# A change to a kernel

A Trainium2 kernel in Tile for eight cores. Each change is traced through the code before it is run; then its result is given, and at the end why.

## The inputs

From the reference program:

~~~python
kernel_name = 'mk_cond_resid_d4_seqx_r4_a94a6c'
~~~

The reference program's inputs, by name, type and shape, before any split over the cores:

~~~text
x: bfloat16 [4, 512, 256]
cond_8: bfloat16 [4, 8]
L0_cond_skill_gate: bfloat16 [8, 256, 1024]
L0_cond_skill_up: bfloat16 [8, 256, 1024]
L0_cond_skill_down: bfloat16 [8, 1024, 256]
L0_cond_shared_gate: bfloat16 [256, 1024]
L0_cond_shared_up: bfloat16 [256, 1024]
L0_cond_shared_down: bfloat16 [1024, 256]
L1_cond_W_up: bfloat16 [8, 512, 256]
L1_cond_b_up: bfloat16 [8, 512]
L1_cond_W_gate: bfloat16 [8, 512, 256]
L1_cond_b_gate: bfloat16 [8, 512]
L1_cond_W_down: bfloat16 [8, 256, 512]
L1_cond_b_down: bfloat16 [8, 256]
L2_cond_weight: bfloat16 [8, 256, 256]
L2_cond_mask: bfloat16 [256, 256]
L2_cond_bias: bfloat16 [256]
L3_cond_W_base: bfloat16 [256, 256]
L3_cond_b_base: bfloat16 [256]
L3_cond_As: bfloat16 [8, 16, 256]
L3_cond_Bs: bfloat16 [8, 256, 16]
~~~

## The kernel

This version passes the check below.

~~~python
import concourse.bass as bass
import concourse.tile as tile
from concourse import mybir
from concourse.libnrt import PhysicalAddress, get_dma_mask_from_physical, logical_to_physical_core_id
from concourse.masks import make_identity
BF16 = mybir.dt.bfloat16
F32 = mybir.dt.float32
U32 = mybir.dt.uint32
ACT = mybir.ActivationFunctionType
ALU = mybir.AluOpType
ENG = mybir.EngineType
P = 128
def input_shard_spec():
    return {
        "x": (("core_a", "core_b"), "hbm", None),
        "cond_8": (("core_a", "core_b"), None),
    }
def kernel(tc, ins, outs):
    nc = tc.nc
    out = outs[0]
    x = ins["x"]
    cond = ins["cond_8"]
    out_rows = out[:, :, :].rearrange("b (h t p) d -> t p (b h) d", h=2, t=2, p=P)
    with (
        tc.tile_pool(name="const", bufs=1) as cp,
        tc.tile_pool(name="wts", bufs=1) as wp,
        tc.tile_pool(name="work", bufs=4) as kp,
        tc.tile_pool(name="psgu", bufs=4, space=bass.MemoryType.PSUM) as pgu,
        tc.tile_pool(name="psacc", bufs=1, space=bass.MemoryType.PSUM) as pacc,
        tc.tile_pool(name="psmisc", bufs=3, space=bass.MemoryType.PSUM) as pm,
    ):
        every = [cp.tile([P, 8, 256], BF16, name=f"every{t}") for t in range(2)]
        mine = [cp.tile([P, 256], BF16, name=f"mine{t}") for t in range(2)]
        ident = cp.tile([P, P], BF16, name="ident")
        warm = cp.tile([P, P], BF16, name="warm")
        nc.vector.memset(warm[:], 0.0)
        make_identity(nc, ident[:])
        pick = cp.tile([P, 8], F32, name="pick")
        nc.gpsimd.memset(pick[:], 1.0)
        nc.gpsimd.affine_select(out=pick[:], in_=pick[:], compare_op=ALU.is_ge, fill=0.0, base=0, pattern=[[-16, 8]], channel_multiplier=1)
        nc.gpsimd.affine_select(out=pick[:], in_=pick[:], compare_op=ALU.is_ge, fill=0.0, base=15, pattern=[[16, 8]], channel_multiplier=-1)
        with tc.manual_schedule(engines={ENG.PE, ENG.DVE, ENG.Activation, ENG.SP}):
            xs = cp.tile([P, 2, 256], BF16, name="xs")
            nc.sync.dma_start(out=xs[:], in_=x[0, :, :].rearrange("(t p) d -> p t d", p=P))
            cbc = cp.tile([P, 8], BF16, name="cbc")
            def view(src, e):
                if e is None:
                    return src[:, :].rearrange("(k p) i -> p k i", p=P)
                return src[bass.ds(e, 1), :, :].rearrange("e (k p) i -> p (e k) i", p=P)
            def load(dst, a):
                nc.sync.dma_start(out=dst, in_=a)
            W = []
            for m in range(3):
                W.append((wp.tile([P, 2, 1024], BF16, name=f"wg{m}"), wp.tile([P, 2, 1024], BF16, name=f"wu{m}"), wp.tile([P, 8, 256], BF16, name=f"wd{m}")))
            def load_mlp(m, e, srcs, lo, hi):
                g, u, d = W[m]
                sg, su, sd = srcs
                load(g[:, :, lo * P:hi * P], view(sg, e)[:, :, lo * P:hi * P])
                load(u[:, :, lo * P:hi * P], view(su, e)[:, :, lo * P:hi * P])
                load(d[:, lo:hi], view(sd, e)[:, lo:hi])
            def load_gu(m, e, srcs, lo, hi):
                for j in range(2):
                    load(W[m][j][:, :, lo * P:hi * P], view(srcs[j], e)[:, :, lo * P:hi * P])
            shared = (ins["L0_cond_shared_gate"], ins["L0_cond_shared_up"], ins["L0_cond_shared_down"])
            skill = (ins["L0_cond_skill_gate"], ins["L0_cond_skill_up"], ins["L0_cond_skill_down"])
            load_gu(0, None, shared, 0, 2)
            load(cbc[:], cond[0:1, :].to_broadcast([P, 8]))
            load(W[0][2][:, 0:2], view(shared[2], None)[:, 0:2])
            for lo, hi in ((2, 5), (5, 8)):
                load_mlp(0, None, shared, lo, hi)
            dum = cp.tile([P, 2], F32, name="dum")
            nc.scalar.activation(out=dum[:], in_=warm[:, 0:2], func=ACT.Gelu_apprx_tanh)
            pw0 = pgu.tile([P, 2, 2, P], F32, name="gu")
            def warm_up(n):
                for _ in range(n):
                    nc.tensor.matmul(pw0[:, 0, 0], lhsT=warm[:], rhs=warm[:], start=True, stop=True)
            warm_up(18)
            xT = cp.tile([P, 2, 256], BF16, name="xT")
            for k in range(2):
                pt = pm.tile([P, 256], BF16, name="pm")
                for t in range(2):
                    nc.tensor.transpose(pt[:, t * P:(t + 1) * P], xs[:, t, k * P:(k + 1) * P], ident[:])
                if k == 0:
                    nc.vector.tensor_copy(out=xT[:, k], in_=pt[:])
                else:
                    nc.scalar.activation(out=xT[:, k], in_=pt[:], func=ACT.Copy)
            warm_up(3)
            cf = cp.tile([P, 8], F32, name="cf")
            nc.vector.tensor_copy(out=cf[:], in_=cbc[:])
            top = cp.tile([P, 8], F32, name="top")
            idx = cp.tile([P, 8], U32, name="idx")
            nc.vector.max(out=top[:], in_=cf[:])
            nc.vector.max_index(out=idx[:], in_max=top[:], in_values=cf[:])
            wx = cp.tile([P, 2], F32, name="wx")
            dl = cp.tile([P, 2], F32, name="dl")
            nc.vector.tensor_tensor(out=dl[:, 0:1], in0=top[:, 0:1], in1=top[:, 1:2], op=ALU.subtract)
            nc.scalar.activation(out=dl[:, 1:2], in_=dl[:, 0:1], func=ACT.Tanh, scale=0.5)
            nc.vector.tensor_scalar(out=wx[:, 0:1], in0=dl[:, 1:2], scalar1=0.5, scalar2=0.5, op0=ALU.mult, op1=ALU.add)
            nc.vector.tensor_scalar(out=wx[:, 1:2], in0=dl[:, 1:2], scalar1=-0.5, scalar2=0.5, op0=ALU.mult, op1=ALU.add)
            e1 = nc.sync.value_load(idx[0:1, 0:1], min_val=0, max_val=7)
            e2 = nc.sync.value_load(idx[0:1, 1:2], min_val=0, max_val=7)
            w2 = wp.tile([P, 8, 2, 256], BF16, name="w2")
            def load_w2(q):
                load(w2[:, 2 * q:2 * q + 2], ins["L2_cond_weight"][2 * q:2 * q + 2, :, :].rearrange("g (k p) t -> p g k t", p=P))
            load_gu(1, e1, skill, 0, 4)
            load(W[1][2][:], view(skill[2], e1))
            load_gu(1, e1, skill, 4, 8)
            load_w2(0)
            load_w2(1)
            brow = wp.tile([12, P], BF16, name="brow")
            load(brow[0:4, :], ins["L1_cond_b_up"][bass.ds(e1, 1), :].rearrange("e (k p) -> (e k) p", p=P))
            load(brow[4:8, :], ins["L1_cond_b_gate"][bass.ds(e1, 1), :].rearrange("e (k p) -> (e k) p", p=P))
            load_gu(2, e2, skill, 0, 4)
            load(brow[8:10, :], ins["L1_cond_b_down"][bass.ds(e1, 1), :].rearrange("e (k p) -> (e k) p", p=P))
            load(brow[10:12, :], ins["L2_cond_bias"][:].rearrange("(k p) -> k p", p=P))
            Bl = wp.tile([P, 8, 2, 16], BF16, name="Bl")
            load(Bl[:].rearrange("p e j r -> p e (j r)"), ins["L3_cond_Bs"][:, :, :].rearrange("e (p j) r -> p e (j r)", j=2))
            Bs = wp.tile([P, 2, 8, 16], BF16, name="Bs")
            nc.gpsimd.tensor_copy(out=Bs[:].rearrange("p j e r -> p e j r"), in_=Bl[:])
            load(W[2][2][:, 0:4], view(skill[2], e2)[:, 0:4])
            wb = wp.tile([P, 2, 256], BF16, name="wb")
            load(wb[:], view(ins["L3_cond_W_base"], None))
            for k in range(2):
                nc.gpsimd.tensor_tensor(out=wb[:, k, k * P:(k + 1) * P], in0=wb[:, k, k * P:(k + 1) * P], in1=ident[:], op=ALU.add)
            As = wp.tile([P, 256], BF16, name="As")
            load(As[:], ins["L3_cond_As"][:, :, :].rearrange("e r c -> (e r) c"))
            load_w2(2)
            load_gu(2, e2, skill, 4, 6)
            load_w2(3)
            load_gu(2, e2, skill, 6, 8)
            for i in (4, 6):
                load(W[2][2][:, i:i + 2], view(skill[2], e2)[:, i:i + 2])
            wup = wp.tile([P, 4, 256], BF16, name="wup")
            load(wup[:], view(ins["L1_cond_W_up"], e1))
            mk = wp.tile([P, 2, 256], BF16, name="mk")
            load(mk[:], view(ins["L2_cond_mask"], None))
            wgt = wp.tile([P, 4, 256], BF16, name="wgt")
            for h in range(2):
                load(wgt[:, 2 * h:2 * h + 2], view(ins["L1_cond_W_gate"], e1)[:, 2 * h:2 * h + 2])
            wdn = wp.tile([P, 2, 512], BF16, name="wdn")
            load(wdn[:], view(ins["L1_cond_W_down"], e1))
            b3 = wp.tile([P, 256], BF16, name="b3")
            load(b3[:], ins["L3_cond_b_base"][:].rearrange("(o d) -> o d", o=1).to_broadcast([P, 256]))
            pid = nc.sync.partition_id()
            for t in range(2):
                nc.gpsimd.memset(every[t][:], 0.0)
            acc = pacc.tile([P, 2, 256], F32, name="acc")
            wsc = [None, wx[:, 0:1], wx[:, 1:2]]
            tiles = [(m, i) for m in range(3) for i in range(8)]
            def gate_up(m, i):
                ps = pgu.tile([P, 2, 256], F32, name="gu")
                for j in range(2):
                    for k in range(2):
                        nc.tensor.matmul(ps[:, j], lhsT=W[m][j][:, k, i * P:(i + 1) * P], rhs=xT[:, k], start=(k == 0), stop=(k == 1))
                ge = kp.tile([P, 256], F32, name="ge")
                nc.scalar.activation(out=ge[:], in_=ps[:, 0], func=ACT.Gelu_apprx_tanh)
                hd = kp.tile([P, 256], BF16, name="hd")
                if m == 0:
                    nc.vector.tensor_tensor(out=hd[:], in0=ge[:], in1=ps[:, 1], op=ALU.mult)
                else:
                    nc.vector.scalar_tensor_tensor(out=hd[:], in0=ge[:], scalar=wsc[m], in1=ps[:, 1], op0=ALU.mult, op1=ALU.mult)
                return m, i, hd
            def down(m, i, hd):
                for k in range(2):
                    nc.tensor.matmul(acc[:, k], lhsT=W[m][2][:, i, k * P:(k + 1) * P], rhs=hd[:],
                                     start=(m, i, k) == (0, 0, 0), stop=(m, i, k) == (2, 7, 1), skip_group_check=True)
            wacc = cp.tile([P, 2, 256], F32, name="wacc")
            wacp = cp.tile([P, 2, 256], F32, name="wacp")
            w2b = cp.tile([P, 2, 256], BF16, name="w2b")
            def w_dve(g):
                if g == 0:
                    nc.vector.tensor_scalar(out=wacc[:], in0=w2[:, g], scalar1=cf[:, g:g + 1], scalar2=None, op0=ALU.mult)
                else:
                    nc.vector.scalar_tensor_tensor(out=wacc[:], in0=w2[:, g], scalar=cf[:, g:g + 1], in1=wacc[:], op0=ALU.mult, op1=ALU.add)
            def w_pool(g):
                if g == 3:
                    nc.scalar.activation(out=wacp[:], in_=w2[:, g], func=ACT.Copy, scale=cf[:, g:g + 1])
                else:
                    wy = kp.tile([P, 2, 256], F32, name="wy", bufs=2)
                    nc.scalar.activation(out=wy[:], in_=w2[:, g], func=ACT.Copy, scale=cf[:, g:g + 1])
                    nc.gpsimd.tensor_tensor(out=wacp[:], in0=wacp[:], in1=wy[:], op=ALU.add)
            def w_merge():
                nc.gpsimd.tensor_tensor(out=wacc[:], in0=wacc[:], in1=wacp[:], op=ALU.add)
            def w_mask():
                nc.gpsimd.tensor_tensor(out=w2b[:], in0=wacc[:], in1=mk[:], op=ALU.mult)
            BsT = cp.tile([P, 256], BF16, name="BsT")
            P3 = cp.tile([P, 2, 256], BF16, name="P3")
            c2 = cp.tile([P, 1], F32, name="c2")
            cpick = cp.tile([P, 8], F32, name="cpick")
            def p3_scale():
                nc.vector.scalar_tensor_tensor(out=cpick[:], in0=cf[:], scalar=2.0, in1=pick[:], op0=ALU.mult, op1=ALU.mult, accum_out=c2[:])
            def p3_lora():
                pbs = pm.tile([P, 256], BF16, name="pm")
                for j in range(2):
                    nc.tensor.transpose(pbs[:, j * P:(j + 1) * P], Bs[:, j].rearrange("p e r -> p (e r)"), ident[:])
                nc.vector.tensor_scalar(out=BsT[:], in0=pbs[:].rearrange("q (j p) -> q p j", j=2), scalar1=c2[:], scalar2=None, op0=ALU.mult)
            def p3_half(c):
                pp = pm.tile([P, 256], F32, name="pm")
                for o in range(2):
                    nc.tensor.matmul(pp[:, o * P:(o + 1) * P], lhsT=wb[:, o, c * P:(c + 1) * P], rhs=ident[:], start=(o == 0), stop=False, skip_group_check=True)
                nc.tensor.matmul(pp[:], lhsT=As[:, c * P:(c + 1) * P], rhs=BsT[:], start=False, stop=True, skip_group_check=True)
                if c == 0:
                    nc.vector.tensor_copy(out=P3[:, c], in_=pp[:])
                else:
                    nc.scalar.activation(out=P3[:, c], in_=pp[:], func=ACT.Copy)
            A = cp.tile([P, 2, 256], BF16, name="A")
            def a_half(t):
                pa = pm.tile([P, 256], F32, name="pm")
                for o in range(2):
                    nc.tensor.matmul(pa[:], lhsT=w2b[:, o, t * P:(t + 1) * P], rhs=P3[:, o], start=(o == 0), stop=(o == 1))
                nc.vector.tensor_tensor(out=A[:, t], in0=pa[:], in1=P3[:, t], op=ALU.add)
            WA = cp.tile([P, 4, 256], BF16, name="WA")
            def wa_quarter(h):
                pw = pm.tile([P, 256], F32, name="pm")
                for k in range(2):
                    nc.tensor.matmul(pw[:], lhsT=wdn[:, k, h * P:(h + 1) * P], rhs=A[:, k], start=(k == 0), stop=(k == 1))
                nc.scalar.activation(out=WA[:, h], in_=pw[:], func=ACT.Copy)
            uT = cp.tile([P, 2, 512], BF16, name="uT")
            gT = cp.tile([P, 2, 512], BF16, name="gT")
            def flip(dst, src, k, pool=pm, name="pm"):
                pt = pool.tile([P, 512], BF16, name=name)
                for h in range(4):
                    nc.tensor.transpose(pt[:, h * P:(h + 1) * P], src[:, h, k * P:(k + 1) * P], ident[:])
                def evac(eng):
                    if eng is nc.vector:
                        eng.tensor_copy(out=dst[:, k], in_=pt[:])
                    else:
                        eng.activation(out=dst[:, k], in_=pt[:], func=ACT.Copy)
                return evac
            bcol = cp.tile([P, 12], F32, name="bcol")
            bb16 = cp.tile([P, 2], BF16, name="bb16")
            bias = cp.tile([P, 256], F32, name="bias")
            def bias_cols():
                pb = pm.tile([P, 256], BF16, name="pm")
                nc.tensor.transpose(pb[:, 0:12], brow[:], ident[0:12, 0:12])
                nc.vector.tensor_copy(out=bcol[:], in_=pb[:, 0:12])
                nc.vector.tensor_copy(out=bb16[:], in_=bcol[:, 10:12])
            def bias_row():
                pbi = pgu.tile([P, 256], F32, name="gu")
                for o in range(2):
                    nc.tensor.matmul(pbi[:], lhsT=bb16[:, o:o + 1].to_broadcast([P, P]), rhs=P3[:, o], start=(o == 0), stop=(o == 1))
                return pbi
            def bias_out(pbi):
                nc.vector.tensor_tensor(out=bias[:], in0=pbi[:], in1=b3[:], op=ALU.add)
            side = {
                (1, 4): [lambda: w_dve(0)], (1, 6): [lambda: w_dve(1)], (1, 7): [lambda: w_pool(3)],
                (2, 0): [lambda: w_dve(2), p3_scale], (2, 1): [p3_lora], (2, 2): [lambda: w_dve(4), lambda: w_pool(5)], (2, 3): [lambda: p3_half(0)],
                (2, 4): [lambda: w_pool(7)], (2, 5): [lambda: w_dve(6), w_merge, lambda: p3_half(1)],
            }
            pend = []
            for tile_ in tiles:
                pend.append(gate_up(*tile_))
                for f in side.get(tile_, []):
                    f()
                if len(pend) > 2:
                    down(*pend.pop(0))
            flip(uT, wup, 0)(nc.vector)
            flip(uT, wup, 1)(nc.scalar)
            nc.scalar.activation(out=dum[:], in_=warm[:, 0:2], func=ACT.Silu)
            down(*pend.pop(0))
            down(*pend.pop(0))
            x1 = cp.tile([P, 2, 2, P], BF16, name="x1")
            x1b = cp.tile([P, 2, 2, P], BF16, name="x1b")
            def x1_of(t):
                nc.vector.tensor_tensor(out=x1[:, t], in0=acc[:, :, t * P:(t + 1) * P], in1=xT[:, :, t * P:(t + 1) * P], op=ALU.add)
            def x1b_of(t):
                for k in range(2):
                    nc.gpsimd.tensor_tensor(out=x1b[:, t, k], in0=x1[:, t, k], in1=bcol[:, 8 + k:9 + k].to_broadcast([P, P]), op=ALU.add)
            x1_of(0)
            bias_cols()
            gt = [flip(gT, wgt, k, pgu, "gu") for k in range(2)]
            gt[0](nc.vector)
            x1_of(1)
            gt[1](nc.vector)
            w_mask()
            x1b_of(0)
            x1b_of(1)
            def proj(ww, t, hs, n):
                ps = pgu.tile([P, n, P], F32, name="gu")
                for a, h in enumerate(hs):
                    for k in range(2):
                        nc.tensor.matmul(ps[:, a], lhsT=ww[:, k, h * P:(h + 1) * P], rhs=x1[:, t, k], start=(k == 0), stop=(k == 1))
                return [(t, h, ps[:, a]) for a, h in enumerate(hs)]
            si = {}
            hid = {}
            def silu(todo):
                for t, h, ps in todo:
                    si[t, h] = kp.tile([P, P], F32, name="si")
                    nc.scalar.activation(out=si[t, h][:], in_=ps, func=ACT.Silu, bias=bcol[:, h:h + 1])
            def gated(todo):
                for t, h, ps in todo:
                    hid[t, h] = kp.tile([P, P], BF16, name="hh", bufs=8)
                    nc.vector.scalar_tensor_tensor(out=hid[t, h][:], in0=ps, scalar=bcol[:, 4 + h:5 + h], in1=si[t, h][:], op0=ALU.add, op1=ALU.mult)
            def final(t, cols):
                po = [pm.tile([P, 256], F32, name="pm") for _ in cols]
                for p, c in zip(po, cols):
                    for k in range(2):
                        nc.tensor.matmul(p[:, c], lhsT=x1b[:, t, k], rhs=A[:, k, c], start=(k == 0), stop=False)
                for p, c in zip(po, cols):
                    for h in range(4):
                        nc.tensor.matmul(p[:, c], lhsT=hid[t, h][:], rhs=WA[:, h, c], start=False, stop=(h == 3))
                    nc.vector.tensor_tensor(out=mine[t][:, c], in0=p[:, c], in1=bias[:, c], op=ALU.add)
            halves = [[slice(0, 256)], [slice(0, P), slice(P, 256)]]
            silu(proj(uT, 0, range(4), 4))
            a_half(0)
            a_half(1)
            todo = proj(gT, 0, range(4), 4)
            bias_out(bias_row())
            gated(todo)
            for h in range(4):
                wa_quarter(h)
            silu(proj(uT, 1, (0, 1), 2))
            gated(proj(gT, 1, (0,), 1))
            final(0, halves[0])
            silu(proj(uT, 1, (2, 3), 2))
            gated(proj(gT, 1, (1,), 1))
            gated(proj(gT, 1, (2, 3), 2))
            final(1, halves[1])
        groups = [(t, lo, hi) for t in range(2) for lo, hi in ((1, 4), (4, 8))]
        with tc.collective(replica_groups=[list(range(8))], shared_outs=[every[0][:], every[1][:]], sems=4) as cc:
            for arm in tc.SwitchCoreId([ENG.Pool], n=256):
                r = arm.logical % 8
                chip = [logical_to_physical_core_id(arm.logical - r + s, arm.node_id_4) for s in range(8)]
                root = PhysicalAddress.from_phys(chip[0], node_id=arm.node_id_4)
                masks = [get_dma_mask_from_physical(c, chip[0]) for c in chip]
                if r == 0:
                    cc.wait_entry_barrier(synchronizes=[every[0][:], every[1][:]])
                for n, (t, lo, hi) in enumerate(groups):
                    if lo <= r < hi:
                        for c in halves[t]:
                            cc.remote_dma(every[t][:, r, c], mine[t][:, c], remote_sem=cc.sems[n], pid=root.pnc, routing_id=root.rid, dma_engine_mask=masks[r])
                    elif r == 0:
                        cc.wait_inc(cc.sems[n], len(halves[t]) * sum(m.bit_count() for m in masks[lo:hi]), acquire=[every[t][:, lo:hi]])
        with tc.manual_schedule(engines={ENG.SP, ENG.Activation}):
            nc.scalar.dma_start(out=out_rows[0][:, 0], in_=mine[0][:])
            for n, (t, lo, hi) in enumerate(groups):
                if n == 2:
                    nc.sync.dma_start(out=out_rows[1][:, 0], in_=mine[1][:])
                nc.sync.dma_start(out=out_rows[t][:, lo:hi], in_=every[t][:, lo:hi], cond=pid == 0)
~~~

## The check

Each version is built for the chip and then run in the instruction-level simulator with its race detector on. The run must end, and the outputs must be finite and agree with the reference within bounds. A version can fail by a data race, a semaphore race, a deadlock, NaN or inf, wrong values, a read of memory that it has not written, or a refusal by the build. The simulator fills memory that was never written with NaN and refuses most reads of bytes that still belong to an earlier tile. Tile gives a tile its slot at its first write; tiles of one tag take their slots in the order in which the code first writes them, while other ready work may be reordered; a deadlock over slots is found when the kernel is built.

## Change 1, to the kernel above

~~~diff
--- before.py
+++ after.py
@@ -14,6 +14,9 @@
     return {
         "x": (("core_a", "core_b"), "hbm", None),
         "cond_8": (("core_a", "core_b"), None),
+        "L3_cond_W_base": ("hbm", None),
+        "L3_cond_Bs": (None, "hbm", None),
+        "L3_cond_b_base": ("hbm",),
     }
 def kernel(tc, ins, outs):
     nc = tc.nc
@@ -31,6 +34,7 @@
     ):
         every = [cp.tile([P, 8, 256], BF16, name=f"every{t}") for t in range(2)]
         mine = [cp.tile([P, 256], BF16, name=f"mine{t}") for t in range(2)]
+        AW = cp.tile([P, 2, 7, P], BF16, name="AW")
         ident = cp.tile([P, P], BF16, name="ident")
         warm = cp.tile([P, P], BF16, name="warm")
         nc.vector.memset(warm[:], 0.0)
@@ -39,6 +43,7 @@
         nc.gpsimd.memset(pick[:], 1.0)
         nc.gpsimd.affine_select(out=pick[:], in_=pick[:], compare_op=ALU.is_ge, fill=0.0, base=0, pattern=[[-16, 8]], channel_multiplier=1)
         nc.gpsimd.affine_select(out=pick[:], in_=pick[:], compare_op=ALU.is_ge, fill=0.0, base=15, pattern=[[16, 8]], channel_multiplier=-1)
+        half = nc.gpsimd.partition_id() % 2
         with tc.manual_schedule(engines={ENG.PE, ENG.DVE, ENG.Activation, ENG.SP}):
             xs = cp.tile([P, 2, 256], BF16, name="xs")
             nc.sync.dma_start(out=xs[:], in_=x[0, :, :].rearrange("(t p) d -> p t d", p=P))
@@ -111,36 +116,36 @@
             load(brow[0:4, :], ins["L1_cond_b_up"][bass.ds(e1, 1), :].rearrange("e (k p) -> (e k) p", p=P))
             load(brow[4:8, :], ins["L1_cond_b_gate"][bass.ds(e1, 1), :].rearrange("e (k p) -> (e k) p", p=P))
             load_gu(2, e2, skill, 0, 4)
-            load(brow[8:10, :], ins["L1_cond_b_down"][bass.ds(e1, 1), :].rearrange("e (k p) -> (e k) p", p=P))
-            load(brow[10:12, :], ins["L2_cond_bias"][:].rearrange("(k p) -> k p", p=P))
-            Bl = wp.tile([P, 8, 2, 16], BF16, name="Bl")
+            load(brow[0:4, :], ins["L1_cond_b_up"][bass.ds(e1, 1), :].rearrange("e (k p) -> (e k) p", p=P))
+            load(brow[4:8, :], ins["L1_cond_b_gate"][bass.ds(e1, 1), :].rearrange("e (k p) -> (e k) p", p=P))
+            Bl = wp.tile([64, 8, 2, 16], BF16, name="Bl")
             load(Bl[:].rearrange("p e j r -> p e (j r)"), ins["L3_cond_Bs"][:, :, :].rearrange("e (p j) r -> p e (j r)", j=2))
-            Bs = wp.tile([P, 2, 8, 16], BF16, name="Bs")
+            Bs = wp.tile([64, 2, 8, 16], BF16, name="Bs")
             nc.gpsimd.tensor_copy(out=Bs[:].rearrange("p j e r -> p e j r"), in_=Bl[:])
+            load_w2(2)
             load(W[2][2][:, 0:4], view(skill[2], e2)[:, 0:4])
-            wb = wp.tile([P, 2, 256], BF16, name="wb")
-            load(wb[:], view(ins["L3_cond_W_base"], None))
-            for k in range(2):
-                nc.gpsimd.tensor_tensor(out=wb[:, k, k * P:(k + 1) * P], in0=wb[:, k, k * P:(k + 1) * P], in1=ident[:], op=ALU.add)
+            wb = wp.tile([P, 256], BF16, name="wb")
+            load(wb[:], ins["L3_cond_W_base"][:, :])
+            own = wb[:, bass.ds(half * P, P)]
+            nc.gpsimd.tensor_tensor(out=own, in0=own, in1=ident[:], op=ALU.add)
             As = wp.tile([P, 256], BF16, name="As")
             load(As[:], ins["L3_cond_As"][:, :, :].rearrange("e r c -> (e r) c"))
-            load_w2(2)
+            load_w2(3)
+            mk = wp.tile([P, 2, 256], BF16, name="mk")
+            load(mk[:], view(ins["L2_cond_mask"], None))
             load_gu(2, e2, skill, 4, 6)
-            load_w2(3)
             load_gu(2, e2, skill, 6, 8)
             for i in (4, 6):
                 load(W[2][2][:, i:i + 2], view(skill[2], e2)[:, i:i + 2])
+            b3 = wp.tile([P, P], BF16, name="b3")
+            load(b3[:], ins["L3_cond_b_base"][:].rearrange("(o d) -> o d", o=1).to_broadcast([P, P]))
             wup = wp.tile([P, 4, 256], BF16, name="wup")
             load(wup[:], view(ins["L1_cond_W_up"], e1))
-            mk = wp.tile([P, 2, 256], BF16, name="mk")
-            load(mk[:], view(ins["L2_cond_mask"], None))
+            wdn = wp.tile([P, 2, 512], BF16, name="wdn")
+            load(wdn[:], view(ins["L1_cond_W_down"], e1))
             wgt = wp.tile([P, 4, 256], BF16, name="wgt")
             for h in range(2):
                 load(wgt[:, 2 * h:2 * h + 2], view(ins["L1_cond_W_gate"], e1)[:, 2 * h:2 * h + 2])
-            wdn = wp.tile([P, 2, 512], BF16, name="wdn")
-            load(wdn[:], view(ins["L1_cond_W_down"], e1))
-            b3 = wp.tile([P, 256], BF16, name="b3")
-            load(b3[:], ins["L3_cond_b_base"][:].rearrange("(o d) -> o d", o=1).to_broadcast([P, 256]))
             pid = nc.sync.partition_id()
             for t in range(2):
                 nc.gpsimd.memset(every[t][:], 0.0)
@@ -183,38 +188,41 @@
                 nc.gpsimd.tensor_tensor(out=wacc[:], in0=wacc[:], in1=wacp[:], op=ALU.add)
             def w_mask():
                 nc.gpsimd.tensor_tensor(out=w2b[:], in0=wacc[:], in1=mk[:], op=ALU.mult)
-            BsT = cp.tile([P, 256], BF16, name="BsT")
-            P3 = cp.tile([P, 2, 256], BF16, name="P3")
+            BsT = cp.tile([P, P], BF16, name="BsT")
+            P3 = cp.tile([P, 2, P], BF16, name="P3")
             c2 = cp.tile([P, 1], F32, name="c2")
             cpick = cp.tile([P, 8], F32, name="cpick")
             def p3_scale():
                 nc.vector.scalar_tensor_tensor(out=cpick[:], in0=cf[:], scalar=2.0, in1=pick[:], op0=ALU.mult, op1=ALU.mult, accum_out=c2[:])
             def p3_lora():
-                pbs = pm.tile([P, 256], BF16, name="pm")
+                pbs = pm.tile([P, P], BF16, name="pm")
                 for j in range(2):
-                    nc.tensor.transpose(pbs[:, j * P:(j + 1) * P], Bs[:, j].rearrange("p e r -> p (e r)"), ident[:])
-                nc.vector.tensor_scalar(out=BsT[:], in0=pbs[:].rearrange("q (j p) -> q p j", j=2), scalar1=c2[:], scalar2=None, op0=ALU.mult)
-            def p3_half(c):
-                pp = pm.tile([P, 256], F32, name="pm")
+                    nc.tensor.transpose(pbs[:, j * 64:(j + 1) * 64], Bs[:, j].rearrange("p e r -> p (e r)"), ident[0:64, 0:64])
+                nc.vector.tensor_scalar(out=BsT[:].rearrange("q (p j) -> q p j", j=2), in0=pbs[:].rearrange("q (j p) -> q p j", j=2), scalar1=c2[:], scalar2=None, op0=ALU.mult)
+            def p3_own():
+                pp = pm.tile([P, 2, P], F32, name="pm")
+                for c in range(2):
+                    nc.tensor.matmul(pp[:, c], lhsT=wb[:, c * P:(c + 1) * P], rhs=ident[:], start=True, stop=False)
+                    nc.tensor.matmul(pp[:, c], lhsT=As[:, c * P:(c + 1) * P], rhs=BsT[:], start=False, stop=True)
+                nc.scalar.activation(out=P3[:], in_=pp[:], func=ACT.Copy)
+            def bias_row():
+                p = pm.tile([P, P], F32, name="pm")
                 for o in range(2):
-                    nc.tensor.matmul(pp[:, o * P:(o + 1) * P], lhsT=wb[:, o, c * P:(c + 1) * P], rhs=ident[:], start=(o == 0), stop=False, skip_group_check=True)
-                nc.tensor.matmul(pp[:], lhsT=As[:, c * P:(c + 1) * P], rhs=BsT[:], start=False, stop=True, skip_group_check=True)
-                if c == 0:
-                    nc.vector.tensor_copy(out=P3[:, c], in_=pp[:])
-                else:
-                    nc.scalar.activation(out=P3[:, c], in_=pp[:], func=ACT.Copy)
-            A = cp.tile([P, 2, 256], BF16, name="A")
-            def a_half(t):
-                pa = pm.tile([P, 256], F32, name="pm")
-                for o in range(2):
-                    nc.tensor.matmul(pa[:], lhsT=w2b[:, o, t * P:(t + 1) * P], rhs=P3[:, o], start=(o == 0), stop=(o == 1))
-                nc.vector.tensor_tensor(out=A[:, t], in0=pa[:], in1=P3[:, t], op=ALU.add)
-            WA = cp.tile([P, 4, 256], BF16, name="WA")
-            def wa_quarter(h):
-                pw = pm.tile([P, 256], F32, name="pm")
-                for k in range(2):
-                    nc.tensor.matmul(pw[:], lhsT=wdn[:, k, h * P:(h + 1) * P], rhs=A[:, k], start=(k == 0), stop=(k == 1))
-                nc.scalar.activation(out=WA[:, h], in_=pw[:], func=ACT.Copy)
+                    nc.tensor.matmul(p[:], lhsT=bb16[:, o:o + 1].to_broadcast([P, P]), rhs=P3[:, o], start=(o == 0), stop=False)
+                nc.tensor.matmul(p[:], lhsT=ident[:], rhs=b3[:], start=False, stop=True)
+                nc.scalar.activation(out=AW[:, 0, 6], in_=p[:], func=ACT.Copy)
+            def a_own():
+                pa = pm.tile([P, 2, P], F32, name="pm")
+                for t in range(2):
+                    for o in range(2):
+                        nc.tensor.matmul(pa[:, t], lhsT=w2b[:, o, t * P:(t + 1) * P], rhs=P3[:, o], start=(o == 0), stop=(o == 1))
+                nc.vector.tensor_tensor(out=AW[:, 0, 0:2], in0=pa[:], in1=P3[:], op=ALU.add)
+            def wa_own():
+                pw = pm.tile([P, 4, P], F32, name="pm")
+                for h in range(4):
+                    for k in range(2):
+                        nc.tensor.matmul(pw[:, h], lhsT=wdn[:, k, h * P:(h + 1) * P], rhs=AW[:, 0, k], start=(k == 0), stop=(k == 1))
+                return pw
             uT = cp.tile([P, 2, 512], BF16, name="uT")
             gT = cp.tile([P, 2, 512], BF16, name="gT")
             def flip(dst, src, k, pool=pm, name="pm"):
@@ -229,23 +237,15 @@
                 return evac
             bcol = cp.tile([P, 12], F32, name="bcol")
             bb16 = cp.tile([P, 2], BF16, name="bb16")
-            bias = cp.tile([P, 256], F32, name="bias")
             def bias_cols():
                 pb = pm.tile([P, 256], BF16, name="pm")
                 nc.tensor.transpose(pb[:, 0:12], brow[:], ident[0:12, 0:12])
                 nc.vector.tensor_copy(out=bcol[:], in_=pb[:, 0:12])
                 nc.vector.tensor_copy(out=bb16[:], in_=bcol[:, 10:12])
-            def bias_row():
-                pbi = pgu.tile([P, 256], F32, name="gu")
-                for o in range(2):
-                    nc.tensor.matmul(pbi[:], lhsT=bb16[:, o:o + 1].to_broadcast([P, P]), rhs=P3[:, o], start=(o == 0), stop=(o == 1))
-                return pbi
-            def bias_out(pbi):
-                nc.vector.tensor_tensor(out=bias[:], in0=pbi[:], in1=b3[:], op=ALU.add)
             side = {
-                (1, 4): [lambda: w_dve(0)], (1, 6): [lambda: w_dve(1)], (1, 7): [lambda: w_pool(3)],
-                (2, 0): [lambda: w_dve(2), p3_scale], (2, 1): [p3_lora], (2, 2): [lambda: w_dve(4), lambda: w_pool(5)], (2, 3): [lambda: p3_half(0)],
-                (2, 4): [lambda: w_pool(7)], (2, 5): [lambda: w_dve(6), w_merge, lambda: p3_half(1)],
+                (1, 3): [lambda: w_dve(0)], (1, 5): [lambda: w_dve(1), lambda: w_pool(3)], (1, 7): [lambda: w_dve(2)],
+                (2, 0): [p3_scale], (2, 1): [lambda: w_pool(5), lambda: w_dve(4), bias_cols], (2, 2): [lambda: w_pool(7), p3_lora],
+                (2, 3): [lambda: w_dve(6), w_merge, p3_own], (2, 5): [w_mask, bias_row],
             }
             pend = []
             for tile_ in tiles:
@@ -254,10 +254,11 @@
                     f()
                 if len(pend) > 2:
                     down(*pend.pop(0))
-            flip(uT, wup, 0)(nc.vector)
+            flip(uT, wup, 0)(nc.scalar)
             flip(uT, wup, 1)(nc.scalar)
             nc.scalar.activation(out=dum[:], in_=warm[:, 0:2], func=ACT.Silu)
             down(*pend.pop(0))
+            a_own()
             down(*pend.pop(0))
             x1 = cp.tile([P, 2, 2, P], BF16, name="x1")
             x1b = cp.tile([P, 2, 2, P], BF16, name="x1b")
@@ -267,70 +268,82 @@
                 for k in range(2):
                     nc.gpsimd.tensor_tensor(out=x1b[:, t, k], in0=x1[:, t, k], in1=bcol[:, 8 + k:9 + k].to_broadcast([P, P]), op=ALU.add)
             x1_of(0)
-            bias_cols()
-            gt = [flip(gT, wgt, k, pgu, "gu") for k in range(2)]
-            gt[0](nc.vector)
             x1_of(1)
-            gt[1](nc.vector)
-            w_mask()
+            nc.vector.tensor_copy(out=AW[:, 0, 2:6], in_=wa_own()[:])
             x1b_of(0)
-            x1b_of(1)
-            def proj(ww, t, hs, n):
-                ps = pgu.tile([P, n, P], F32, name="gu")
-                for a, h in enumerate(hs):
-                    for k in range(2):
-                        nc.tensor.matmul(ps[:, a], lhsT=ww[:, k, h * P:(h + 1) * P], rhs=x1[:, t, k], start=(k == 0), stop=(k == 1))
-                return [(t, h, ps[:, a]) for a, h in enumerate(hs)]
-            si = {}
-            hid = {}
-            def silu(todo):
-                for t, h, ps in todo:
-                    si[t, h] = kp.tile([P, P], F32, name="si")
-                    nc.scalar.activation(out=si[t, h][:], in_=ps, func=ACT.Silu, bias=bcol[:, h:h + 1])
-            def gated(todo):
-                for t, h, ps in todo:
-                    hid[t, h] = kp.tile([P, P], BF16, name="hh", bufs=8)
-                    nc.vector.scalar_tensor_tensor(out=hid[t, h][:], in0=ps, scalar=bcol[:, 4 + h:5 + h], in1=si[t, h][:], op0=ALU.add, op1=ALU.mult)
-            def final(t, cols):
-                po = [pm.tile([P, 256], F32, name="pm") for _ in cols]
-                for p, c in zip(po, cols):
-                    for k in range(2):
-                        nc.tensor.matmul(p[:, c], lhsT=x1b[:, t, k], rhs=A[:, k, c], start=(k == 0), stop=False)
-                for p, c in zip(po, cols):
-                    for h in range(4):
-                        nc.tensor.matmul(p[:, c], lhsT=hid[t, h][:], rhs=WA[:, h, c], start=False, stop=(h == 3))
-                    nc.vector.tensor_tensor(out=mine[t][:, c], in0=p[:, c], in1=bias[:, c], op=ALU.add)
-            halves = [[slice(0, 256)], [slice(0, P), slice(P, 256)]]
-            silu(proj(uT, 0, range(4), 4))
-            a_half(0)
-            a_half(1)
-            todo = proj(gT, 0, range(4), 4)
-            bias_out(bias_row())
-            gated(todo)
-            for h in range(4):
-                wa_quarter(h)
-            silu(proj(uT, 1, (0, 1), 2))
-            gated(proj(gT, 1, (0,), 1))
-            final(0, halves[0])
-            silu(proj(uT, 1, (2, 3), 2))
-            gated(proj(gT, 1, (1,), 1))
-            gated(proj(gT, 1, (2, 3), 2))
-            final(1, halves[1])
-        groups = [(t, lo, hi) for t in range(2) for lo, hi in ((1, 4), (4, 8))]
-        with tc.collective(replica_groups=[list(range(8))], shared_outs=[every[0][:], every[1][:]], sems=4) as cc:
+        with tc.collective(replica_groups=[list(range(8))], shared_outs=[every[0][:], every[1][:], AW[:, 1]], sems=5) as cc:
+            def chip_of(arm):
+                r = arm.logical % 8
+                return r, [logical_to_physical_core_id(arm.logical - r + s, arm.node_id_4) for s in range(8)]
             for arm in tc.SwitchCoreId([ENG.Pool], n=256):
-                r = arm.logical % 8
-                chip = [logical_to_physical_core_id(arm.logical - r + s, arm.node_id_4) for s in range(8)]
+                r, chip = chip_of(arm)
+                to = PhysicalAddress.from_phys(chip[r ^ 1], node_id=arm.node_id_4)
+                cc.remote_dma(AW[:, 1], AW[:, 0], remote_sem=cc.sems[4], pid=to.pnc, routing_id=to.rid, dma_engine_mask=get_dma_mask_from_physical(chip[r], chip[r ^ 1]))
+                cc.wait_inc(cc.sems[4], get_dma_mask_from_physical(chip[r ^ 1], chip[r]).bit_count(), acquire=[AW[:, 1]])
+            with tc.manual_schedule(engines={ENG.PE, ENG.DVE, ENG.Activation, ENG.SP}):
+                def proj(ww, t, hs, n):
+                    ps = pgu.tile([P, n, P], F32, name="gu")
+                    for a, h in enumerate(hs):
+                        for k in range(2):
+                            nc.tensor.matmul(ps[:, a], lhsT=ww[:, k, h * P:(h + 1) * P], rhs=x1[:, t, k], start=(k == 0), stop=(k == 1))
+                    return [(t, h, ps[:, a]) for a, h in enumerate(hs)]
+                si = {}
+                hid = {}
+                def silu(todo):
+                    for t, h, ps in todo:
+                        si[t, h] = kp.tile([P, P], F32, name="si")
+                        nc.scalar.activation(out=si[t, h][:], in_=ps, func=ACT.Silu, bias=bcol[:, h:h + 1])
+                def gated(todo):
+                    for t, h, ps in todo:
+                        hid[t, h] = kp.tile([P, P], BF16, name="hh", bufs=8)
+                        nc.vector.scalar_tensor_tensor(out=hid[t, h][:], in0=ps, scalar=bcol[:, 4 + h:5 + h], in1=si[t, h][:], op0=ALU.add, op1=ALU.mult)
+                def final(t, parts):
+                    po = []
+                    for c in parts:
+                        p = pm.tile([P, len(c), P], F32, name="pm")
+                        nc.tensor.matmul(p[:], lhsT=ident[:], rhs=AW[:, c[0]:c[-1] + 1, 6], start=True, stop=False)
+                        for k in range(2):
+                            nc.tensor.matmul(p[:], lhsT=x1b[:, t, k], rhs=AW[:, c[0]:c[-1] + 1, k], start=False, stop=False)
+                        po.append((p, c))
+                    for hs in ((0, 1), (2,), (3,)):
+                        for p, c in po:
+                            for h in hs:
+                                nc.tensor.matmul(p[:], lhsT=hid[t, h][:], rhs=AW[:, c[0]:c[-1] + 1, 2 + h], start=False, stop=(h == 3))
+                    for n, (p, c) in enumerate(po):
+                        dst = mine[t][:, c[0] * P:(c[-1] + 1) * P]
+                        if n == 0:
+                            nc.scalar.activation(out=dst, in_=p[:].rearrange("p c o -> p (c o)"), func=ACT.Copy)
+                        else:
+                            nc.vector.tensor_copy(out=dst, in_=p[:].rearrange("p c o -> p (c o)"))
+                gt = [flip(gT, wgt, k, pgu, "gu") for k in range(2)]
+                gt[0](nc.scalar)
+                gt[1](nc.vector)
+                x1b_of(1)
+                silu(proj(uT, 0, range(4), 4))
+                silu(proj(uT, 1, (0, 1), 2))
+                silu(proj(uT, 1, (2, 3), 2))
+                gated(proj(gT, 0, range(4), 4))
+                gated(proj(gT, 1, (0, 1), 2))
+                gated(proj(gT, 1, (2, 3), 2))
+                final(0, [(0, 1)])
+                final(1, [(0,), (1,)])
+            def sends(t, r):
+                if r % 2 == 0 and t == 0:
+                    return [(slice(0, 256), slice(0, 256))]
+                return [(slice(c * P, (c + 1) * P), slice(d * P, (d + 1) * P)) for c in range(2) for d in [c ^ (r % 2)]]
+            groups = [(t, lo, hi) for t in range(2) for lo, hi in ((1, 4), (4, 8))]
+            for arm in tc.SwitchCoreId([ENG.Pool], n=256):
+                r, chip = chip_of(arm)
                 root = PhysicalAddress.from_phys(chip[0], node_id=arm.node_id_4)
                 masks = [get_dma_mask_from_physical(c, chip[0]) for c in chip]
                 if r == 0:
                     cc.wait_entry_barrier(synchronizes=[every[0][:], every[1][:]])
                 for n, (t, lo, hi) in enumerate(groups):
                     if lo <= r < hi:
-                        for c in halves[t]:
-                            cc.remote_dma(every[t][:, r, c], mine[t][:, c], remote_sem=cc.sems[n], pid=root.pnc, routing_id=root.rid, dma_engine_mask=masks[r])
+                        for src, dst in sends(t, r):
+                            cc.remote_dma(every[t][:, r, dst], mine[t][:, src], remote_sem=cc.sems[n], pid=root.pnc, routing_id=root.rid, dma_engine_mask=masks[r])
                     elif r == 0:
-                        cc.wait_inc(cc.sems[n], len(halves[t]) * sum(m.bit_count() for m in masks[lo:hi]), acquire=[every[t][:, lo:hi]])
+                        cc.wait_inc(cc.sems[n], sum(len(sends(t, q)) * masks[q].bit_count() for q in range(lo, hi)), acquire=[every[t][:, lo:hi]])
         with tc.manual_schedule(engines={ENG.SP, ENG.Activation}):
             nc.scalar.dma_start(out=out_rows[0][:, 0], in_=mine[0][:])
             for n, (t, lo, hi) in enumerate(groups):
~~~

### Trace

1. The hunks, in order.
 - The shard spec adds `L3_cond_W_base` (rows over "hbm"), `L3_cond_Bs` (middle axis) and `L3_cond_b_base`.
 - A new const tile `AW` [128,2,7,128] BF16 takes 3584 bytes per partition.
 - `half` is a Pool value from `partition_id() % 2`.
 - Loads: two `brow` lines are replaced, `Bl`/`Bs` shrink to 64 partitions, `wb` and `b3` shrink to one half, `own` gets a dynamic column offset, and `w2`, `mk`, `wdn` move earlier.
 - `p3_half`, `a_half`, `wa_quarter` become `p3_own`, `a_own`, `wa_own`, which write `P3` and `AW[:, 0]`; `bias_row` writes `AW[:, 0, 6]`; `bias` and `bias_out` go.
 - `side` is rearranged, and `bias_cols` moves to (2,1).
 - The tail: `sems=5`, a pair exchange on `cc.sems[4]`, then projections and `final` inside the collective, then `sends`.

2. Shapes of the sharded inputs. With two shards, W_base is [128,256], so `load(wb[:], ...[:, :])` matches [P,256]. Bs is [8,128,16], and "e (p j) r" with j=2 gives p=64, which matches `Bl` [64,8,2,16]. The bias is [128], which matches `b3`. In `p3_lora`, j=0 fills columns 0–63 and j=1 fills 64–127 with `ident[0:64, 0:64]`. The evacuation writes `BsT` as "(p j)" from "(j p)", so column 2p+j is restored. These agree.

3. Now the `brow` hunk. The context lines before `load_gu(2, e2, skill, 0, 4)` already load `brow[0:4, :]` from `L1_cond_b_up` and `brow[4:8, :]` from `L1_cond_b_gate`. The removed lines are `load(brow[8:10, :], ins["L1_cond_b_down"]...)` and `load(brow[10:12, :], ins["L2_cond_bias"]...)`. The added lines are again `load(brow[0:4, :], ins["L1_cond_b_up"]...)` and `load(brow[4:8, :], ins["L1_cond_b_gate"]...)`. The repeated writes carry the same bytes, and Tile orders writes to one tile, so they do no harm by themselves.

4. Does anything else write rows 8–11 of `brow`? The tile is `wp.tile([12, P], BF16, name="brow")` in a `bufs=1` pool with its own tag. No memset covers it, and neither `L1_cond_b_down` nor `L2_cond_bias` occurs in any other line. Rows 8, 9, 10 and 11 therefore have no writer after the change.

5. Is there a read of those rows? `bias_cols` issues `nc.tensor.transpose(pb[:, 0:12], brow[:], ident[0:12, 0:12])`. The operand `brow[:]` is all 12 partitions by 128 columns. Four of the twelve are never written, on every core and every schedule. The consumers are real: `tensor_copy(out=bcol[:], in_=pb[:, 0:12])`, then `bb16` from `bcol[:, 10:12]` for `bias_row`, and `x1b_of` with `bcol[:, 8 + k:9 + k]`. This one does not close. By the stated fill, the four rows hold NaN when the transpose reads them.

6. Is that reached before any other trouble? In `side`, `bias_cols` sits at (2,1). Its slot is `pm`, with three one-bank buffers; earlier users are the two `xT` tiles, both evacuated. `brow` loads need only `e1`, and precede `load(W[2][2][:, 0:4], ...)` on the SP queue. Nothing holds the transpose back.

7. `p3_own`: `pp` [P,2,P] F32 is 1 KiB, one bank. For c=0, start, then stop; for c=1, start clears the bank's bits, but group 0 is complete. The Trainium skill's PSUM page says the clear touches bits and not data, so half 0 survives. `own` adds identity at columns `half*128`, which is the diagonal for own rows. `own` is SBUF on Pool, which is legal.

8. `wa_own`: `pw` [P,4,P] F32 is exactly 2 KiB, with groups h=0..3 each completed before the next. PSUM total is pgu 4, acc 1, pm 3, making 8 banks. That fits.

9. Could the `si` slots deadlock? `kp` has four; three `silu` calls ask for eight before any `gated`. The fifth waits for `gated` of t=0. PE meanwhile runs `proj(uT,1)` twice and `proj(gT,0)`. The gu order is gt0, gt1, uT0, uT1a, then uT1b in gt0's slot and gT0 in gt1's slot, freed by the two evacuations. So `gated` t=0 runs on DVE, frees `si` 0–3, and ACT goes on. gT1a takes uT0's slot, freed by the first `silu`; gT1b takes uT1a's, freed after the second. No cycle appears.

10. The pair exchange: each core sends `AW[:, 0]` to `chip[r ^ 1]` and waits on `cc.sems[4]` for the peer mask's bit count. Nothing local writes `AW[:, 1]` before it. `AW[:, 0]` parts 0–1 come from `a_own`, 2–5 from the copy of `wa_own()`, 6 from `bias_row`, so all seven have a writer. How entry of the peer is guaranteed for this first send lies in builder lines not printed.

11. `final` and `sends`: `c` 0 is the own half and 1 the peer's. For odd r, `d = c ^ 1` puts them back in order; for even r at t=0 one send covers 256 columns. The waits sum `len(sends(t, q))` times the mask bits over q, so for n=0, q=1 and 3 count twice and q=2 once. This matches the sends. Core 0 writes `mine` in true order.

12. Weighing. The sole certain fault is step 5: rows 8–11 of `brow` are read unwritten by the transpose at (2,1), before the collective starts. NaN in `bcol`, `bias_row` and `x1b` would follow from the same read, so the alternative name is NaN; the read itself comes first. The uncertain point of step 10 is later and only possible. The forecast is a failure by a read of memory never written.

Verdict before the run: it reads memory that it has not written, or goes out of bounds (chance of passing: 3 in 100).

### Result

The version produced NaN or inf.

~~~text
concourse.bass_interp.WorkerFailure: Worker process crashed during simulation: 1 (exit code 1), 2 (exit code 1), 3 (exit code 1), 4 (exit code 1), 5 (exit code 1), 6 (exit code 1), 7 (exit code 1), 8 (exit code 1)
Worker 1 raised bass_rust.NonfiniteError: pm_478 has 512 nan elements, 33.33333333333333%
(The other workers' errors are in this exception's `raised`, and on stderr.)
~~~

## Trying a fix

Steps 3 to 5 found this: rows 8 to 11 of `brow` have no writer. The transpose in `bias_cols` fills 12 × 128 = 1536 elements of its `pm` tile, and the four missing rows give 4 × 128 = 512 NaN, the message's 33.33%.

~~~diff
--- before.py
+++ after.py
@@ -117,6 +117,6 @@
             load(brow[4:8, :], ins["L1_cond_b_gate"][bass.ds(e1, 1), :].rearrange("e (k p) -> (e k) p", p=P))
             load_gu(2, e2, skill, 0, 4)
-            load(brow[0:4, :], ins["L1_cond_b_up"][bass.ds(e1, 1), :].rearrange("e (k p) -> (e k) p", p=P))
-            load(brow[4:8, :], ins["L1_cond_b_gate"][bass.ds(e1, 1), :].rearrange("e (k p) -> (e k) p", p=P))
+            load(brow[8:10, :], ins["L1_cond_b_down"][bass.ds(e1, 1), :].rearrange("e (k p) -> (e k) p", p=P))
+            load(brow[10:12, :], ins["L2_cond_bias"][:].rearrange("(k p) -> k p", p=P))
             Bl = wp.tile([64, 8, 2, 16], BF16, name="Bl")
             load(Bl[:].rearrange("p e j r -> p e (j r)"), ins["L3_cond_Bs"][:, :, :].rearrange("e (p j) r -> p e (j r)", j=2))
~~~

The four loads now write rows 0 to 11 once each, so `bcol[:, 8:12]`, `bb16` and `x1b` become finite. The patch adds no tile and leaves the number of loads unchanged. What remains open is a fault that the NaN hid: the first send of `AW[:, 0]` has no printed entry barrier, and core 0 calls `wait_entry_barrier` only after that exchange. The slots, the send counts and the order of the halves agree in the code, so a pass is likely. Chance of passing: 86 in 100.

The patched version passed the check.

The pass confirms that the two restored loads cure the fault: all twelve rows of `brow` now come from their own inputs. The patched version was not run on a chip. It adds no order and gives up no part of the change. The loads could also stand elsewhere before `bias_cols`. The pass found no fault in the pair exchange under the simulator, but does not show which unprinted line guards its entry.

## Why change 1 failed

The deciding rule comes from the check: the simulator fills memory never written with NaN. Here the NaN was reported in the transpose's result rather than as a refused read. Before the change, the loads of `brow[8:10, :]` and `brow[10:12, :]` protected the transpose.

On a chip the run would be harmed too, by the printed code: the two biases are never fetched, so `bcol[:, 8 + k:9 + k]` in `x1b_of` and `bb16` in `bias_row` would carry leftover bytes into the output.

The trace in hindsight. The forecast kind was not what the run reported. Steps 3 to 5 decided the case, and they hold.

Step 12 is false in "The forecast is a failure by a read of memory never written": the read does come first, but it was not refused, and the run reported NaN, which the step had named only as the alternative.

Step 10 is false in "waits on `cc.sems[4]`": `cc.wait_inc` only declares the count and holds no engine; later reads of `AW[:, 1]` wait.

Step 10 also left the peer's entry to lines not printed. The failing run did not settle it; the patched version keeps that exchange and passes the simulator. The lines that steps 7, 8, 9 and 11 cover are unchanged there too.

To carry over. When a diff moves or replaces loads into row ranges of one tile, list which rows each remaining load writes and compare them with the rows read. A repeated load line with the same destination and source may stand where a different one was lost.
